# Choice of split key steps in the second attention layer, and when the range checks start

A Trainium2 kernel in Tile, reviewed for correctness before it was run.

## The reference

~~~python
import numpy as np
import jax
import jax.numpy as jnp
def _softmax(x, axis=-1):
    return jax.nn.softmax(x, axis=axis)
def _gelu(x):
    return jax.nn.gelu(x, approximate=True)
def _silu(x):
    return jax.nn.silu(x)
def _sigmoid(x):
    return jax.nn.sigmoid(x)
def _layernorm(x, axis=-1, eps=1e-5):
    m = jnp.mean(x, axis=axis, keepdims=True)
    v = jnp.var(x, axis=axis, keepdims=True)
    return (x - m) / jnp.sqrt(v + eps)
def _scatter_add(tgt, idx, src, axis=0):
    return tgt.at[idx].add(src)
def _segment_sum(src, seg, n):
    return jax.ops.segment_sum(src, seg, n)
kernel_name = 'mk_conv_seq_d2_conv_nhwc256_a2aab9'
def setup_inputs(seed: int = 0):
    np.random.seed(seed)
    _w = jnp.asarray
    def _rec_inputs():
        import jax
        import jax.numpy as jnp
        _gk = jax.random.key(seed)
        x = -0.0002928 + 1 * jax.random.normal(jax.random.fold_in(_gk, 1), (4, 64, 64, 256), jnp.float32)
        return x
    x = _rec_inputs()
    def _L0_conv_setup():
        import jax, jax.numpy as jnp
        import numpy as np
        C = 256
        CQK = C // 8
        key = jax.random.key(seed)
        ks = jax.random.split(key, 8)
        B, H, W = (4, 64, 64)
        inputs = jax.random.normal(ks[0], (B, H, W, C), dtype=jnp.float32)
        s = 1.0 / np.sqrt(C)
        Wq = jax.random.normal(ks[1], (C, CQK), dtype=jnp.float32) * s
        bq = jnp.zeros((CQK,), dtype=jnp.float32)
        Wk = jax.random.normal(ks[2], (C, CQK), dtype=jnp.float32) * s
        bk = jnp.zeros((CQK,), dtype=jnp.float32)
        Wv = jax.random.normal(ks[3], (C, C), dtype=jnp.float32) * s
        bv = jnp.zeros((C,), dtype=jnp.float32)
        gamma = jnp.float32(0.7)
        return {'inputs': inputs, 'Wq': Wq, 'bq': bq, 'Wk': Wk, 'bk': bk, 'Wv': Wv, 'bv': bv, 'gamma': gamma}
    _L0_conv_all = _L0_conv_setup()
    _L0_conv_in = {k: v for k, v in _L0_conv_all.items() if k in ('Wq', 'bq', 'Wk', 'bk', 'Wv', 'bv', 'gamma', )}
    del _L0_conv_all
    def _L1_conv_setup():
        import jax, jax.numpy as jnp
        import numpy as np
        B, H, W, C = (4, 64, 64, 256)
        CQK, CV = (C // 8, C // 2)
        key = jax.random.key(seed)
        ks = jax.random.split(key, 5)
        s = lambda cin: 1.0 / np.sqrt(cin)
        return {'x': jax.random.normal(ks[0], (B, H, W, C), jnp.float32), 'Wf': jax.random.normal(ks[1], (C, CQK), jnp.float32) * s(C), 'bf': jnp.zeros((CQK,), jnp.float32), 'Wg': jax.random.normal(ks[2], (C, CQK), jnp.float32) * s(C), 'bg': jnp.zeros((CQK,), jnp.float32), 'Wh': jax.random.normal(ks[3], (C, CV), jnp.float32) * s(C), 'bh': jnp.zeros((CV,), jnp.float32), 'Wo': jax.random.normal(ks[4], (CV, C), jnp.float32) * s(CV), 'bo': jnp.zeros((C,), jnp.float32)}
    _L1_conv_all = _L1_conv_setup()
    _L1_conv_in = {k: v for k, v in _L1_conv_all.items() if k in ('Wf', 'bf', 'Wg', 'bg', 'Wh', 'bh', 'Wo', 'bo', )}
    del _L1_conv_all
    return {
        "x": x,
        "L0_conv_Wq": _L0_conv_in["Wq"],
        "L0_conv_bq": _L0_conv_in["bq"],
        "L0_conv_Wk": _L0_conv_in["Wk"],
        "L0_conv_bk": _L0_conv_in["bk"],
        "L0_conv_Wv": _L0_conv_in["Wv"],
        "L0_conv_bv": _L0_conv_in["bv"],
        "L0_conv_gamma": _L0_conv_in["gamma"],
        "L1_conv_Wf": _L1_conv_in["Wf"],
        "L1_conv_bf": _L1_conv_in["bf"],
        "L1_conv_Wg": _L1_conv_in["Wg"],
        "L1_conv_bg": _L1_conv_in["bg"],
        "L1_conv_Wh": _L1_conv_in["Wh"],
        "L1_conv_bh": _L1_conv_in["bh"],
        "L1_conv_Wo": _L1_conv_in["Wo"],
        "L1_conv_bo": _L1_conv_in["bo"],
    }
def reference(x, L0_conv_Wq, L0_conv_bq, L0_conv_Wk, L0_conv_bk, L0_conv_Wv, L0_conv_bv, L0_conv_gamma, L1_conv_Wf, L1_conv_bf, L1_conv_Wg, L1_conv_bg, L1_conv_Wh, L1_conv_bh, L1_conv_Wo, L1_conv_bo):
    import jax
    import jax.numpy as jnp
    def _L0_conv_ref(inputs, Wq, bq, Wk, bk, Wv, bv, gamma):
        import jax, jax.numpy as jnp
        import numpy as np
        C = 256
        CQK = C // 8
        B, H, W, Cin = inputs.shape
        N = H * W
        x = inputs.reshape(B, N, Cin)
        q = x @ Wq + bq
        k = x @ Wk + bk
        v = x @ Wv + bv
        energy = jnp.einsum('bnd,bmd->bnm', q, k)
        attn = jax.nn.softmax(energy, axis=-1)
        x_out = jnp.einsum('bnm,bmc->bnc', attn, v)
        out = gamma * x_out.reshape(B, H, W, Cin) + inputs
        return out
    def _L1_conv_ref(x, Wf, bf, Wg, bg, Wh, bh, Wo, bo):
        import jax, jax.numpy as jnp
        import numpy as np
        B, H, W, C = (4, 64, 64, 256)
        CQK, CV = (C // 8, C // 2)
        b, h, w, c = x.shape
        hw = h * w
        xt = x.reshape(b, hw, c)
        f = xt @ Wf + bf
        g = xt @ Wg + bg
        v = xt @ Wh + bh
        s = jnp.einsum('bqd,bkd->bqk', g, f)
        beta = jax.nn.softmax(s, axis=-1)
        o = jnp.einsum('bqk,bkd->bqd', beta, v)
        o = o @ Wo + bo
        return x + o.reshape(b, h, w, c)
    def _gn(v, G=32, eps=1e-5):
        B_, H_, W_, C_ = v.shape
        g = v.reshape(B_, H_, W_, G, C_ // G)
        m = jnp.mean(g, axis=(1, 2, 4), keepdims=True)
        s = jnp.var(g, axis=(1, 2, 4), keepdims=True)
        return ((g - m) / jnp.sqrt(s + eps)).reshape(v.shape)
    def _ln_c(v, eps=1e-6):
        m = jnp.mean(v, axis=-1, keepdims=True)
        s = jnp.var(v, axis=-1, keepdims=True)
        return (v - m) / jnp.sqrt(s + eps)
    def _ln_t(v, eps=1e-5):
        m = jnp.mean(v, axis=-1, keepdims=True)
        s = jnp.var(v, axis=-1, keepdims=True)
        return (v - m) / jnp.sqrt(s + eps)
    def _to_tokens(v):
        B_, H_, W_, C_ = v.shape
        return v.reshape(B_, H_ * W_, C_)
    def _from_tokens(t, like):
        return t.reshape(like.shape)
    x = _L0_conv_ref(x, L0_conv_Wq, L0_conv_bq, L0_conv_Wk, L0_conv_bk, L0_conv_Wv, L0_conv_bv, L0_conv_gamma)
    x = _L1_conv_ref(x, L1_conv_Wf, L1_conv_bf, L1_conv_Wg, L1_conv_bg, L1_conv_Wh, L1_conv_bh, L1_conv_Wo, L1_conv_bo)
    return x
~~~

## The kernel before

This version read memory that it had not written, or went out of bounds:

~~~text
RuntimeError: Attempt to read data for sbuf tensor size_468 (id: 99) accessed memory that's uninitialized
~~~

Parts that the change does not touch are left out, as marked.

~~~python
from contextlib import ExitStack
import concourse.bass as bass
import concourse.tile as tile
from concourse import mybir
from concourse.masks import make_identity
from concourse._compat import with_exitstack
F32 = mybir.dt.float32
F32R = mybir.dt.float32r
I32 = mybir.dt.int32
AF = mybir.ActivationFunctionType
ALU = mybir.AluOpType
AX = mybir.AxisListType
P = 128
QB = 512
QB0 = 256
NT = QB // P
S = 32
DOWN = 2.0**-13
EPS = 2.0**-12
UP = 2.0**12
AHEAD = 3
OUT_AT = "5a 6b 11a 12b 13b 14b"
FIRST_OUT_AT = "2a 3a 5a 5b 5b 6b"
LATE_OUT_AT = "9b 10b 12b"
MOVED_AT = 1
KEEP, AHEAD_OF = 3, 1.0
Q_AHEAD = 6
VALUES_FROM = {7: 7 * 16 + 5, 6: 6 * 16 + 9}
VALUES_AT = [(0, ())] + [(2 * j - 2, (3, 7)) for j in range(1, 6)] + [(10, (1, 5, 9)), (13, (1, 5, 9))]
WIDE = 8
MANUAL_FROM = 8
SEEN_FROM, SEEN_EVERY = 17, 6
SPLIT1 = (0, 2, 4, 5, 7, 9, 10, 12, 14)
MOVED_LAST = (2, 3, 4, 5, 6, 7, 8)
WHOLE_LAST = (12, 14)
MOVED_IMAGE = (2, 3, 5, 6, 8, 9, 11, 12)
MOVED_SUMS = (3, 5, 7, 9, 11, 14)
SUM_MIN, SUM_MAX, VALUE_MAX, GAMMA_MAX = 2.0**-64, 2.0**96, 2.0**16, 2.0**14
def general_path(tc, x, w0, w1, wo, bo, gamma, out):
    nc = tc.nc
    B, N, C = x.shape
    NCC, NB, NI = C // P, N // QB, N // (2 * P)
    D = w0[0].shape[1]
    CV = (w0[4].shape[1], w1[4].shape[1])
    with ExitStack() as ctx:
        const = ctx.enter_context(tc.tile_pool(name="g_const", bufs=1))
        data = ctx.enter_context(tc.tile_pool(name="g_data", bufs=1))
        work = ctx.enter_context(tc.tile_pool(name="g_work", bufs=2))
        ps_st = ctx.enter_context(tc.tile_pool(name="g_ps_st", bufs=2, space=bass.MemoryType.PSUM))
        ps_acc = ctx.enter_context(tc.tile_pool(name="g_ps_acc", bufs=1, space=bass.MemoryType.PSUM))
        ps_side = ctx.enter_context(tc.tile_pool(name="g_ps_side", bufs=2, space=bass.MemoryType.PSUM))
        ident = const.tile([P, P], F32, name="g_ident")
        make_identity(nc, ident)
        ones = const.tile([P, P], F32, name="g_ones")
        nc.vector.memset(ones, 1.0)
        sel = const.tile([P, P], F32, name="g_sel")
        nc.vector.memset(sel, 0.0)
        for g in (D, 64 + D):
            nc.vector.memset(sel[:, g : g + 1], -1.0)
        wq, wk, bq, bk, wv, bv = [], [], [], [], [], []
        for l, (q_w, q_b, k_w, k_b, v_w, v_b) in enumerate((w0, w1)):
            for w_list, b_list, w_dram, b_dram, extra, what in (
                (wq, bq, q_w, q_b, 0.0, "q"),
                (wk, bk, k_w, k_b, 1.0, "k"),
            ):
                w_sb = const.tile([P, NCC, P], F32, name=f"g_w{what}{l}")
                nc.vector.memset(w_sb, 0.0)
                b_sb = const.tile([P, 1], F32, name=f"g_b{what}{l}")
                nc.vector.memset(b_sb, 0.0)
                for g in (0, 64):
                    nc.vector.memset(b_sb[g + D : g + D + 1, :], extra)
                    nc.sync.dma_start(w_sb[:, :, g : g + D], w_dram.rearrange("(c p) d -> p c d", p=P))
                    nc.sync.dma_start(b_sb[g : g + D, :], b_dram.rearrange("(d o) -> d o", o=1))
                w_list.append(w_sb)
                b_list.append(b_sb)
            v_sb = const.tile([P, NCC, CV[l]], F32, name=f"g_wv{l}")
            nc.sync.dma_start(v_sb, v_w.rearrange("(c p) d -> p c d", p=P))
            wv.append(v_sb)
            vb_sb = const.tile([P, CV[l]], F32, name=f"g_bv{l}")
            nc.sync.dma_start(vb_sb, v_b.partition_broadcast(P))
            bv.append(vb_sb)
        wo_sb = const.tile([P, C], F32, name="g_wo")
        nc.sync.dma_start(wo_sb, wo)
        bo_sb = const.tile([P, C], F32, name="g_bo")
        nc.sync.dma_start(bo_sb, bo.partition_broadcast(P))
        gamma_sb = const.tile([P, 1], F32, name="g_gamma")
        nc.sync.dma_start(gamma_sb, gamma.partition_broadcast(P))
        def side_psum(name):
            return ps_side.tile([P, QB], F32, tag="g_side", name=name)
        with tc.For_i(0, B, 1, name="g_images") as b:
            xT = []
            for j in range(NB):
                x_nat = work.tile([P, NT, C], F32, tag="g_x_nat", name=f"g_x_nat_{j}")
                src = x[bass.ds(b, 1), j * QB : (j + 1) * QB, :].rearrange("b (t p) c -> p (b t) c", p=P)
                nc.sync.dma_start(x_nat, src)
                xT.append(data.tile([P, NCC, QB], F32, tag="g_xT", bufs=NB, name=f"g_xT_{j}"))
                for c in range(NCC):
                    ps = side_psum(f"g_psx_{j}_{c}")
                    for t in range(NT):
                        nc.tensor.transpose(ps[:, t * P : (t + 1) * P], x_nat[:, t, c * P : (c + 1) * P], ident)
                    nc.vector.tensor_copy(xT[j][:, c, :], ps)
            for l in range(2):
                q_t, k_t, v_t = [], [], []
                for j in range(NB):
                    for dst, w_sb, b_sb, what in ((q_t, wq[l], bq[l], "q"), (k_t, wk[l], bk[l], "k")):
                        dst.append(data.tile([P, QB], F32, tag=f"g_{what}", bufs=NB, name=f"g_{what}_{l}_{j}"))
                        ps = side_psum(f"g_ps{what}_{l}_{j}")
                        for c in range(NCC):
                            nc.tensor.matmul(ps, w_sb[:, c, :], xT[j][:, c, :], start=(c == 0), stop=(c == NCC - 1))
                        nc.scalar.activation(dst[j], ps, AF.Identity, bias=b_sb)
                    v_t.append(data.tile([P, NT, CV[l]], F32, tag=f"g_v{l}", bufs=NB, name=f"g_v_{l}_{j}"))
                    for t in range(NT):
                        ps = side_psum(f"g_psv_{l}_{j}_{t}")[:, : CV[l]]
                        for c in range(NCC):
                            tok = slice(t * P, (t + 1) * P)
                            nc.tensor.matmul(
                                ps, xT[j][:, c, tok], wv[l][:, c, :], start=(c == 0), stop=(c == NCC - 1)
                            )
                        nc.vector.tensor_add(v_t[j][:, t, :], ps, bv[l])
                for j in range(NB):
                    m8 = work.tile([P, NT, NB], F32, tag="g_m8", name=f"g_m8_{l}_{j}")
                    diag = work.tile([P, NT, P], F32, tag="g_diag", name=f"g_diag_{l}_{j}")
                    for t in range(NT):
                        for kb in range(NB):
                            h = slice(64 * (kb % 2), 64 * (kb % 2) + 64)
                            ps = side_psum(f"g_psm_{l}_{j}_{t}_{kb}")
                            nc.tensor.matmul(
                                ps, q_t[j][h, t * P : (t + 1) * P], k_t[kb][h, :], start=True, stop=True
                            )
                            nc.vector.reduce_max(m8[:, t, kb : kb + 1], ps, axis=AX.X)
                        m = work.tile([P, 1], F32, tag="g_m", name=f"g_m_{l}_{j}_{t}")
                        nc.vector.reduce_max(m, m8[:, t, :], axis=AX.X)
                        nc.vector.tensor_scalar(diag[:, t, :], ident, m, None, ALU.mult)
                    ps = side_psum(f"g_psr_{l}_{j}")
                    nc.tensor.matmul(ps, sel, diag.rearrange("p t q -> p (t q)"), start=True, stop=True)
                    nc.vector.tensor_add(q_t[j], q_t[j], ps)
                    acc = ps_acc.tile([P, NCC, QB], F32, tag="g_acc", name=f"g_acc_{l}_{j}")
                    p_sum = work.tile([P, 2, QB], F32, tag="g_p_sum", name=f"g_p_sum_{l}_{j}")
                    for i in range(NI):
                        st = ps_st.tile([P, 2, QB], F32, tag="g_st", name=f"g_st_{l}_{j}_{i}")
                        for g in range(2):
                            kt = 2 * i + g
                            h = slice(64 * g, 64 * g + 64)
                            col = (kt % NT) * P
                            nc.tensor.matmul(
                                st[:, g, :], k_t[kt // NT][h, col : col + P], q_t[j][h, :], start=True, stop=True
                            )
                        p = work.tile([P, 2, QB], F32, tag="g_p", name=f"g_p_{l}_{j}_{i}")
                        nc.scalar.activation(p, st, AF.Exp)
                        if i == 0:
# ... lines 151 to 153 left out
                        for c in range(CV[l] // P):
                            for g in range(2):
                                kt = 2 * i + g
                                nc.tensor.matmul(
# ... lines 158 to 160 left out
                                    start=(kt == 0),
                                    stop=(kt == 2 * NI - 1),
                                )
                    ps = side_psum(f"g_pss_{l}_{j}")
                    for g in range(2):
                        nc.tensor.matmul(ps, ones, p_sum[:, g, :], start=(g == 0), stop=(g == 1))
                    r = work.tile([P, QB], F32, tag="g_r", name=f"g_r_{l}_{j}")
                    nc.vector.reciprocal(r, ps)
                    o_sb = work.tile([P, NCC, QB], F32, tag="g_o", name=f"g_o_{l}_{j}")
# ... lines 170 to 175 left out
                    y = work.tile([P, NT, C], F32, tag="g_y", name=f"g_y_{j}")
# ... lines 177 to 188 left out
def fast_path(ctx: ExitStack, tc: tile.TileContext, x, w0, w1, wo, bo, gamma, out, off):
    nc = tc.nc
    B, N, C = x.shape
    NCC = C // P
    NB = N // QB
    D = w0[0].shape[1]
    CV = (w0[4].shape[1], w1[4].shape[1])
    W = C + 2
    ROW = C + 4
    assert C == 2 * P and CV == (C, P) and D == 32 and N % QB == 0
    G = (4, 2)
    NQ = (N // QB0, N // QB)
    NI = (N // (G[0] * P), N // (G[1] * P))
    NS = QB0 // P
    NH = N // QB0
    split = [[l == 0 or i in SPLIT1 for i in range(NI[l])] for l in range(2)]
    V1 = NI[1] - sum(split[1])
    PER_LAYER = NQ[0] * NI[0]
    PER_IMAGE = 2 * PER_LAYER
    assert NQ[1] * NI[1] == PER_LAYER
    const = ctx.enter_context(tc.tile_pool(name="const", bufs=1))
    data = ctx.enter_context(tc.tile_pool(name="data", bufs=1))
    work = ctx.enter_context(tc.tile_pool(name="work", bufs=2))
    dram = ctx.enter_context(tc.tile_pool(name="dram", bufs=1, space=bass.MemoryType.DRAM))
    ps_main = ctx.enter_context(tc.tile_pool(name="ps_main", bufs=1, space=bass.MemoryType.PSUM))
    ps_side = ctx.enter_context(tc.tile_pool(name="ps_side", bufs=2, space=bass.MemoryType.PSUM))
    turned = {}
    def load_squares(key, tokens):
        t = work.tile([P, NCC, QB0], F32, tag="squares", bufs=2, name="squares_" + "_".join(map(str, key)))
# ... lines 218 to 229 left out
    LEAD_BUFS = sum(split[1])
    LEAD = V1 // NS
    def load_first(h):
        if h < NH:
            tiles = []
            for n in range(h * NS, (h + 1) * NS):
                tiles.append(data.tile([P, C], F32, tag="v1", bufs=V1, name=f"x_nat_{n}"))
                nc.sync.dma_start(tiles[-1], x[0, n * P : (n + 1) * P, :])
            rows[0, 0, h] = (tiles, ident)
    ident = work.tile([P, NT, QB0], F32, tag="moved", bufs=1, name="ident")[:, 0, :P]
# ... lines 240 to 242 left out
    ident_dram = dram.tile([P, P], F32, name="ident_dram")
    nc.sync.dma_start(ident_dram, ident)
    ones = const.tile([P, 1], F32, name="ones")
    nc.vector.memset(ones, 1.0)
    quarters = const.tile([P, NT], F32, name="quarters")
# ... lines 248 to 250 left out
    inverse = const.tile([P, 2, N // P], F32, name="inverse")
    seen_v = const.tile([P, 2, NH], F32, name="seen_v")
    down = const.tile([P, 1], F32, name="down")
# ... lines 254 to 256 left out
    bv1 = const.tile([P, 1], F32, name="bv1")
    gamma_sb = const.tile([P, 1], F32, name="gamma")
    wo_sb = const.tile([P, C], F32, name="wo")
    for l, (q_w, q_b, k_w, k_b, v_w, v_b) in enumerate((w0, w1)):
        queue = (nc.scalar, nc.gpsimd)[l]
        w_sb = work.tile([P, NCC, 2 * D], F32, tag="small", bufs=4, name=f"wqk_whole{l}")
        b_sb = const.tile([P, 1], F32, name=f"bqk{l}")
# ... lines 264 to 266 left out
        w_parts = const.tile([P, NCC, 4 * D], F32R, name=f"wqk{l}")
# ... lines 268 to 272 left out
        v_sb = const.tile([P, NCC, CV[l]], F32, name=f"wv{l}")
# ... lines 274 to 278 left out
    def side_psum(name):
        return ps_side.tile([P, QB], F32, tag="side", name=name)
    v0 = []
    for j in range(NB):
        forms = {}
        for what, col in (("h", 1.0), ("l", 0.0), ("d", -EPS)):
            t = const.tile([P, NT, ROW], F32R, tag=f"v0{what}_{j}", name=f"v0{what}_{j}")
# ... lines 286 to 289 left out
    bias = dram.tile([2, C], F32, name="bias")
    def bias_unit():
        rows = work.tile([P, C], F32, tag="small", bufs=4, name="bias_v")
# ... lines 293 to 295 left out
        wide_bias = work.tile([P, P], F32, tag="small", bufs=4, name="wide_bias")
# ... lines 297 to 300 left out
        rows = work.tile([P, C], F32, tag="small", bufs=4, name="bias_o")
# ... lines 302 to 308 left out
    now = [-1]
    def put(n, slot, *stages):
        todo.setdefault((n, slot), []).extend(stages)
    def lead_psum(key, name, tag):
        if key < (0, 0, 2 * AHEAD):
            return ps_main.tile([P, QB], F32, tag=tag, name=name)
        return side_psum(name)
    def transpose_stages(b, l, h):
        key = (b, l, h)
        lead = b == l == 0 and h % 2 == 1
        def turn():
            tag = "v1_parts" if lead else "xT"
            xT[key] = data.tile([P, NCC, QB0], F32, tag=tag, bufs=LEAD_BUFS if lead else 1, name=f"xT_{b}_{l}_{h}")
# ... lines 322 to 332 left out
        def cut():
            x_parts[key] = [
                (data if lead else work).tile(
# ... lines 336 to 349 left out
    def qk_stages(b, l, h):
# ... lines 351 to 367 left out
        def take():
            t["parts"] = data.tile(
# ... lines 370 to 381 left out
        def rest():
            parts = t["parts"]
            nc.vector.tensor_sub(parts[bottom, :], parts[bottom, :].bitcast(F32), parts[top, :].bitcast(F32))
            if part == 0:
                qk_dram[b, l, j] = dram.tile([2, 2, D, QB], F32, name=f"qk_dram_{b}_{l}_{j}")
# ... lines 387 to 395 left out
    def v_stages(b, l, h):
# ... lines 397 to 414 left out
        def take():
            ps = t["ps"]
            seen = seen_v[:, l, h : h + 1]
            if cut_v:
# ... lines 419 to 421 left out
                else:
                    v = data.tile([P, 3 * NS, P], F32R, tag="v1_parts", bufs=sum(split[1]), name=f"v_{b}_{h}")
                    t["forms"] = [v[:, n * NS : (n + 1) * NS, :] for n in range(3)]
                    v_t[b, h] = dict(zip("hld", t["forms"]))
                if b == B - 1 and h in WHOLE_LAST and l == 1:
                    v_whole[h] = (
                        const.tile([P, G[1], P], F32, tag=kept_whole, name=f"v_whole_{h}")
                        if h == NH - 2
                        else work.tile([P, G[1], P], F32, tag="moved", bufs=1, name=f"v_whole_{h}")
# ... lines 431 to 433 left out
                if b == l == 0:
                    put(SEEN_FROM + SEEN_EVERY * h, "b", lambda: look(t["forms"][0], seen))
                else:
                    nc.scalar.activation(t["forms"][1], ps, AF.Abs, accum_out=seen)
            else:
                v_t[b, h] = data.tile([P, G[1], P], F32, tag="v1", bufs=V1, name=f"v_{b}_{h}")
# ... lines 440 to 452 left out
    def load_q(b, l, j, cols=slice(0, QB), parts=None):
        if (b, l, j) not in q_t:
            q_t[b, l, j] = data.tile([P, QB], F32R, tag="q", bufs=2, name=f"q_{b}_{l}_{j}")
        parts = qk_dram[b, l, j].bitcast(F32R) if parts is None else parts
        load_rows(q_t[b, l, j][:, cols], parts, 0, (0, 0, 1, 1))
    def load_k(b, l, j, cols=slice(0, QB), parts=None):
        if (b, l, j) not in k_t:
            k_t[b, l, j] = data.tile([P, QB], F32R, tag="k", bufs=NB, name=f"k_{b}_{l}_{j}")
# ... lines 461 to 464 left out
    moved_until, in_slot = [0.0, 0.0], {}
    last_block = B * PER_IMAGE - NI[1]
    free_at = {n: -1.0 for n in range(WIDE)}
    free_at.update({(j, what): -1.0 for j in (NB - 2, NB - 1) for what in "hld"})
# ... lines 469 to 471 left out
    def wide(name, until, dtype=F32):
        step = now[0] % PER_IMAGE - PER_LAYER
        until_step = until - (now[0] - now[0] % PER_IMAGE) - PER_LAYER
        def may_have(k):
            if isinstance(k, int):
# ... lines 477 to 487 left out
        if isinstance(which, str):
            return const.tile([P, NT, QB0], dtype, tag=which, name=name)
        if not isinstance(which, int):
            return v0[which[0]][which[1]][:, :, :C]
        return work.tile([P, NT, QB0], dtype, tag=f"wide{which}", bufs=1, name=name)
    def small(name):
        return work.tile([P, C], F32, tag="small", bufs=4, name=name)
    class Step:
        def __init__(self, b, l, j, i):
            self.n = b * PER_IMAGE + l * PER_LAYER + j * NI[l] + i
            self.b, self.l, self.j, self.i = b, l, j, i
            self.first, self.last = i == 0, i == NI[l] - 1
            self.split = split[l][i]
            self.of_last = self.n >= last_block
# ... lines 502 to 506 left out
        def scores(self):
            b, l, j, i = self.b, self.l, self.j, self.i
            n = 2 * QB // G[l]
            q0 = j * n % QB
            index = j * NI[1] + i
            in_pair = index > 0 and index % 2 == 0 if l == 1 else b > 0 and j == i == 0
            tag = "pair" if in_pair else "st"
            st = ps_main.tile([P, G[l], n], F32, tag=tag, name=f"st_{self.key}")
# ... lines 515 to 534 left out
        def move_sum(self):
            b, j, i = self.b, self.j, self.i
            if self.l == 1 and i in self.moved:
                order, both = self.moved.index(i), 1 + self.late
                if order < both:
                    tag = accumulators[2 * (j % 2) + order] if self.late else "moved"
                    pool = const if self.late else work
                    moved_sums[b, j, order] = pool.tile(
# ... lines 543 to 559 left out
        def add_up(self, p_sum):
            if self.l == 0 or self.i in self.moved:
                return
            kept = [i for i in range(NI[1]) if i not in self.moved]
            if self.i == kept[0]:
                first_p.append(self.p)
# ... lines 566 to 583 left out
        def products_second(self, acc, parts, halves=(slice(0, QB // QB0),), between=None):
            v = v_t[self.b, self.i]
            if self.of_last and self.i in v_whole:
                v = v_whole[self.i]
            last_split = max(i for i in SPLIT1 if not (self.of_last and i in WHOLE_LAST))
            for part in parts:
                p, v_part, which, first, last = {
                    "h": lambda: (self.high, v["h"], 0, self.i == SPLIT1[0], False),
                    "l": lambda: (self.low, v["l"], 0, False, self.i == last_split),
                    "d": lambda: (self.d, v["d"], 1, False, False),
# ... lines 594 to 609 left out
    def take_first(b, j, acc, o, s):
        o.append(work.tile([P, W], F32, tag="o", name=f"o_{b}_{j}_{s}"))
        nc.scalar.activation(o[s], acc[2 * s][:, :W], AF.Copy, scale=1.0 + EPS)
    def end_first(b, j, acc, o, n_next):
# ... lines 614 to 618 left out
        def residual(s):
            def issue():
                n = j * NS + s
                g = work.tile([P, 1], F32, tag="g", name=f"g_{key}_{s}")
# ... lines 623 to 630 left out
                if part == 0 and s == 0:
                    x1_dram[b, jj] = dram.tile([QB, C], F32, name=f"x1_dram_{b}_{jj}")
# ... lines 633 to 637 left out
        if j < NQ[0] - 1:
            put(n_next + 1, "b", residual(0))
            put(n_next + 2, "b", residual(1))
        else:
            put(n_next, "a", residual(0))
            put(n_next, "b", residual(1))
    def take_first_two(b, j, acc):
        o = []
        for h in range(QB // QB0):
            o.append(work.tile([P, W], F32, tag="o", name=f"o_{b}_{j}_{h}"))
            nc.scalar.activation(o[h][:, :QB0], acc[0][:, h * QB0 : (h + 1) * QB0], AF.Copy, scale=1.0 + EPS)
        return o
    def end_second(b, j, acc, p_sum, o, n_next):
# ... lines 651 to 654 left out
        def fold():
            sums[0] = data.tile([P, QB], F32, tag="xT", bufs=1, name=f"sums_{key}")
# ... lines 657 to 664 left out
        def store():
            held["dram"] = dram.tile([P, QB], F32, name=f"sums_dram_{key}")
            nc.sync.dma_start(held["dram"], sums[0])
        def gather():
            held["rows"] = data.tile([P, NT, P], F32, tag="xT", bufs=1, name=f"rows_{key}")
# ... lines 670 to 702 left out
        if wait:
            put(n_next + MOVED_AT, "b", lambda: later_sums.append((1.15, n_next + 3, add_moved, None)))
            put(n_next + MOVED_AT, "b", lambda: later_sums.append((0.6, n_next + 4, fold, f"p_sum_{b}_{j}")))
        else:
            put(n_next, "b", add_moved)
            put(n_next + 1, "b", fold)
        out_at = out_at.split()
        put_all(n_next, " ".join(out_at[:-3]), (store, gather, add_rows))
        count_at, *outputs_at = [int(at[:-1]) for at in out_at[-3:]]
        put(n_next + count_at, "b", count)
        put(n_next + count_at + 1, "a", divide)
        for h, at in enumerate(outputs_at):
            multiply, give = output(h)
            put(n_next + at, "b", multiply)
            put(n_next + at + 1, "b", give)
    ending = {}
    def load_last_rows():
        ending["x"] = []
        for h in range(QB // QB0):
            t = work.tile([P, NS, C], F32, tag="squares", bufs=2, name=f"x_last_{h}")
# ... lines 723 to 725 left out
    def last_sums(p_sum):
        for p in (steps[-2].p, moved_sums[B - 1, NQ[1] - 1, 0], steps[-1].p):
            nc.vector.tensor_add(p_sum, p_sum, p)
        ending["sums"] = sums = data.tile([P, QB], F32, tag="xT", bufs=1, name="sums_last")
        nc.vector.tensor_add(sums.rearrange("p (a n) -> p a n", n=QB0), p_sum[:, :NS, :], p_sum[:, NS:, :])
    def last_denominators():
        ps = side_psum("ps_last")
        for t in range(NT):
            nc.tensor.matmul(
                ps[:, t : t + 1], ending["sums"][:, t * P : (t + 1) * P], ones[:, :1], start=True, stop=True
            )
        nc.vector.reciprocal(inverse[:, 1, -NT:], ps[:, :NT])
        in_range(inverse[:, 1, -NT:])
        nc.vector.tensor_scalar(low, size, 1.0, None, ALU.is_lt)
    def count_off():
        count = side_psum("count")[:1, :1]
        nc.tensor.matmul(count, ones, low, start=True, stop=True)
        nc.scalar.copy(off, count)
    def last_outputs(acc, o):
        halves = range(QB // QB0)
        ps = [ps_main.tile([P, 2, QB], F32, tag=("st", "pair")[h], name=f"pso_last_{h}") for h in halves]
        count_off()
        for h in halves:
            nc.vector.tensor_add(o[h][:, :QB0], o[h][:, :QB0], acc[1][:, h * QB0 : (h + 1) * QB0])
            for s in range(NS):
                nc.tensor.matmul(ps[h][:, s, :C], o[h][:, s * P : (s + 1) * P], wo_sb, start=True, stop=True)
        for t in range(NT):
            n = N // P - NT + t
            h, s = divmod(t, NS)
            y = ending["x"][t]
            nc.vector.scalar_tensor_tensor(y, ps[h][:, s, :C], inverse[:, 1, n : n + 1], y, ALU.mult, ALU.add)
            row = N - QB + t * P
            (nc.sync, nc.scalar)[h].dma_start(out[B - 1, row : row + P, :], y)
    def run(stages):
        for u in stages:
            u()
    x_res = {}
    lead = [project_stages(0, 0, h) for h in range(2 * AHEAD)]
    run([u for x in lead[:2] for u in x[0]])
    for h in range(2 * AHEAD):
        run(lead[h][1] + lead[h][2])
        run([u for x in lead[h + 2 : h + 3] for u in x[0]])
    steps = [Step(b, l, j, i) for b in range(B) for l in range(2) for j in range(NQ[l]) for i in range(NI[l])]
    where = {(s.b, s.l, s.j, s.i): n for n, s in enumerate(steps)}
    def put_all(n, at, stages):
        for where, stage in zip(at.split(), stages):
            put(n + int(where[:-1]), where[-1], stage)
    def put_half(n, b, h, at):
        (turn, cut, rest), qk, v = project_stages(b, 1, h)
        load = nothing if h == NH - 1 else lambda: load_squares((b, 1, h), x1_rows(b, h))
        put_all(n, at, (load, turn, cut, rest, qk[0], qk[1], qk[2], qk[3], qk[4], v[0], v[1], v[2]))
    def put_next(n, b, h, at):
        (turn, cut, rest), qk, v = project_stages(b, 0, h)
        def keep():
            turn()
            xT_dram[b, h] = dram.tile([P, NCC, QB0], F32, name=f"xT_dram_{b}_{h}")
            nc.sync.dma_start(xT_dram[b, h], xT[b, 0, h])
        load = lambda: load_half(b, h)
        put_all(n, at, (load, keep, cut, rest, qk[0], qk[1], qk[2], qk[3], qk[4]))
    def put_values(m, b, h):
        v = v_stages(b, 0, h)
        def fetch():
            xT[b, 0, h] = work.tile([P, NCC, QB0], F32, tag="squares", bufs=2, name=f"xT_again_{b}_{h}")
            nc.sync.dma_start(xT[b, 0, h], xT_dram[b, h])
        put(m - 3, "a", fetch)
        put(m, "b", v[0])
        put(m + 1, "a", v[1])
        put(m + 1, "b", v[2])
    idents = {}
    def load_ident(b):
        idents[b] = work.tile([P, P], F32, tag="ident", bufs=1, name=f"ident_{b}")
        nc.sync.dma_start(idents[b], ident_dram)
    def plan(n, b, l, j):
        if l == 0 and j == NQ[0] // 2:
            put(n, "b", lambda: load_ident(b))
        if l == 0 and j >= 1:
            put_half(n, b, j - 1, "3b 5b 5b 6b 7b 8a 8b 8b 9b 8b 9a 11b")
            if b + 1 < B:
                put_next(n, b + 1, j - 1, "0b 1b 1b 2b 3b 4a 4b 4b 5b")
        if l == 1:
            if j == 0:
                put_half(n, b, NH - 1, "2b 3a 3b 4a 5b 6a 6b 6b 7a 7b 8a 8b")
            if b + 1 < B:
                if j == 0:
                    put_next(n, b + 1, NH - 1, "9b 11a 11b 12a 13b 14a 14b 14b 15b")
                else:
                    first, at = VALUES_AT[j]
                    for k, m in enumerate(at):
                        put_values(n + m, b + 1, first + k)
    def x1_rows(b, h):
        jj, part = divmod(h, QB // QB0)
        return x1_dram[b, jj][part * QB0 : (part + 1) * QB0, :]
    steps[0].scores()
    steps[1].scores()
    steps[0].cut_low()
    beyond = Step(B, 0, 0, 0)
    beyond.scores, beyond.split = nothing, False
    keys = [(b, l, j) for b in range(B) for l in range(2) for j in range(NB)][NB:]
    acc, p_sum, o = None, None, []
    tensor_clock, vector_clock = 0.0, 0.0
    put(1, "b", bias_unit)
    size = const.tile([P, 1], F32, name="size")
    low = const.tile([P, 1], F32, name="low")
    def in_range(sums_inverse):
        n = sums_inverse.shape[-1]
        good = small("good")[:, :n]
        nc.vector.tensor_scalar(good, sums_inverse, 1.0 / SUM_MAX, None, ALU.is_ge)
        nc.vector.scalar_tensor_tensor(good, sums_inverse, 1.0 / SUM_MIN, good, ALU.is_le, ALU.mult)
        nc.vector.tensor_reduce(low, good, AX.X, ALU.min)
        nc.vector.tensor_mul(size, size, low)
    def sizes():
        nc.vector.tensor_mul(size, gamma_sb, gamma_sb)
        nc.vector.tensor_scalar(size, size, GAMMA_MAX**2, None, ALU.is_le)
    def seen_values(l):
        good = small("good")[:, :NH]
        nc.vector.tensor_scalar(good, seen_v[:, l, :], VALUE_MAX, None, ALU.is_le)
        nc.vector.tensor_reduce(low, good, AX.X, ALU.min)
        nc.vector.tensor_mul(size, size, low)
    put(PER_LAYER - NI[0], "b", sizes)
    for b in range(B):
        put(b * PER_IMAGE + PER_LAYER - 12, "b", lambda: seen_values(0))
        put(b * PER_IMAGE + PER_LAYER + 5, "b", lambda: in_range(inverse[:, 0, :]))
        put(b * PER_IMAGE + PER_LAYER + NI[1] + 6, "b", lambda: seen_values(1))
        if b < B - 1:
            put((b + 1) * PER_IMAGE + NI[0] + 2, "b", lambda: in_range(inverse[:, 1, :]))
    put(last_block + 12, "b", lambda: in_range(inverse[:, 1, :-NT]))
    put(last_block + 10, "b", load_last_rows)
    for n, s in enumerate(steps):
        if s.first:
            plan(n, s.b, s.l, s.j)
    ordered = ExitStack()
    for n, s in enumerate(steps):
        now[0] = n
        b, l, j = s.b, s.l, s.j
        if n == last_block:
            tc.mark_branch_hint_location("in_range", "LikelyTaken", mybir.ALL_ENGINES)
        if n == MANUAL_FROM:
            ordered.enter_context(tc.manual_schedule())
        if s.first:
            o = []
            acc = [ps_main.tile([P, QB], F32, tag=f"acc{a}", name=f"acc{a}_{b}_{l}_{j}") for a in range(2)]
            if l == 0:
                pair = ps_main.tile([P, 2, QB], F32, tag="pair", name=f"acc_pair_{b}_{j}")
                acc += [pair[:, a, :] for a in range(2)]
            if l == 1:
                p_sum = wide(f"p_sum_{b}_{j}", n + NI[1] + MOVED_AT + 2.5)
        if l == 0 and s.i == NI[0] - 3:
            x_res[b, j] = []
            for t in range(NS):
                x_res[b, j].append(small(f"x_res_{b}_{j}_{t}"))
                row = (j * NS + t) * P
                nc.sync.dma_start(x_res[b, j][t], x[b, row : row + P, :])
                nc.sync.dma_start(out_rows(b, j, t), bias[1, :].partition_broadcast(P))
        if l == 0 and s.i == NI[0] - 2:
            for t in range(NS):
                nc.gpsimd.dma_start(x_res[b, j][t], bias[0, :].partition_broadcast(P), accum_op=ALU.add)
        ahead = steps[n + Q_AHEAD] if n + Q_AHEAD < len(steps) else None
        if ahead is not None and ahead.first:
            k = (ahead.b, ahead.l, ahead.j * (QB0, QB)[ahead.l] // QB)
            if k not in q_t:
                load_q(*k)
        if b == l == j == 0 and s.i == 5:
            load_q(0, 0, 0, slice(QB0, QB), qk_dram[0, 0, 0].bitcast(F32R)[:, :, :, QB0:])
        after, later = (steps[n + k] if n + k < len(steps) else beyond for k in (1, 2))
        early = []
        if b == l == j == 0 and s.i + AHEAD < NB:
            early = [project_stages(0, 0, 2 * (s.i + AHEAD) + k) for k in range(2)]
            run([u for x in early for u in x[0]])
        run(todo.pop((n, "a"), []))
        s.move_sum()
        if l == 0:
            s.cut_both()
            after.cut_low()
        else:
            cost = 1.9 if s.split else 2.2
            tensor_clock += cost + 1.7 * (b + 1 < B and s.i in (3, 7)) + 0.86 * (j > 0 and s.i in (13, 14))
            vector_clock = max(vector_clock, tensor_clock - cost)
            s.cut_both()
            after.cut_low()
            vector_clock += 1.15 * (s.split + after.split)
            if n < len(steps) - 2:
                s.add_up(p_sum)
        if l == 1:
            if n == len(steps) - 2:
                while later_sums:
                    later_sums.pop(0)[2]()
                last_sums(p_sum)
            if s.last:
                o = take_first_two(b, j, acc)
            if s.first and j == 0:
                s.products_second(acc, ("h", "l"))
            later.scores()
            run(todo.pop((n, "b"), []))
            while later_sums and (later_sums[0][1] <= n or vector_clock + later_sums[0][0] <= tensor_clock + AHEAD_OF):
                took, _, issue, _ = later_sums.pop(0)
                issue()
                vector_clock += took
            behind = steps[n - 1] if not s.first and steps[n - 1].split else None
            if s.last and behind:
                behind.products_second(acc, ("d",))
            if n == len(steps) - 1:
                halves = [slice(k, k + 1) for k in range(QB // QB0)]
                s.products_second(acc, ("whole",), halves, last_denominators)
            elif not (s.first and j == 0):
                s.products_second(acc, ("h", "l") if s.split else ("whole",))
            if not s.last and behind:
                behind.products_second(acc, ("d",))
            if n == len(steps) - 1:
                last_outputs(acc, o)
            elif s.last:
                vector_clock += 0.8
                end_second(b, j, acc, p_sum, o, n + 1)
        else:
            for half, what in ((0, "h"), (0, "l"), (1, "h"), (1, "l")) if s.first or s.last else ((0, "h"), (1, "h"), (0, "l"), (1, "l")):
                s.products_first(acc, half, what)
                if s.last and what == "l":
                    take_first(b, j, acc, o, half)
            if early:
                run([u for x in early for u in x[1] + x[2]])
            later.scores()
            run(todo.pop((n, "b"), []))
            for half in (0, 1):
                s.products_first(acc, half, "d")
            if s.last:
                end_first(b, j, acc, o, n + 1)
        over = (min(s.i + 2, NI[l] - 1) + 1) * G[l] // NT if j == NQ[l] - 1 else 0
        while keys and stored.get(keys[0], n + 1) <= n and (keys[0][:2] == (b, l) or keys[0][2] < over):
            load_k(*keys.pop(0))
    for k in sorted(todo):
        run(todo[k])
    ordered.close()
def tile_two_attention_layers(tc: tile.TileContext, *args):
    nc = tc.nc
    with tc.tile_pool(name="flag", bufs=1) as pool:
        off = pool.tile([1, 1], I32, name="off")
        fast_path(tc, *args, off)
# ... lines 962 to 966 left out
_INS = [
# ... lines 968 to 971 left out
def kernel(**inputs):
# ... lines 973 to 977 left out
    for name in _INS:
# ... lines 979 to 982 left out
        a[name] = nc.dram_tensor(f"in_{name}", v.shape, mybir.dt.from_np(v.dtype), kind="ExternalInput").ap()
    shape = inputs["x"].shape
    out = nc.dram_tensor("out", shape, F32, kind="ExternalOutput").ap()
# ... lines 986 to 1001 left out
~~~

## The change

The kernel runs two attention layers over four images as a hand-placed sequence of steps. In the second layer, some key steps use value products split into fp32r parts and the others use plain fp32. This version splits every even step, eight of sixteen, so that split and whole steps alternate and VectorE has less cutting to do. It also places the stage that initialises `size`, the running range-check result, ahead of the first stage that multiplies into it.

~~~diff
--- before.py
+++ after.py
@@ -29,9 +29,9 @@
 VALUES_AT = [(0, ())] + [(2 * j - 2, (3, 7)) for j in range(1, 6)] + [(10, (1, 5, 9)), (13, (1, 5, 9))]
 WIDE = 8
 MANUAL_FROM = 8
 SEEN_FROM, SEEN_EVERY = 17, 6
-SPLIT1 = (0, 2, 4, 5, 7, 9, 10, 12, 14)
+SPLIT1 = (0, 2, 4, 6, 8, 10, 12, 14)
 MOVED_LAST = (2, 3, 4, 5, 6, 7, 8)
 WHOLE_LAST = (12, 14)
 MOVED_IMAGE = (2, 3, 5, 6, 8, 9, 11, 12)
 MOVED_SUMS = (3, 5, 7, 9, 11, 14)
@@ -840,9 +840,9 @@
         good = small("good")[:, :NH]
         nc.vector.tensor_scalar(good, seen_v[:, l, :], VALUE_MAX, None, ALU.is_le)
         nc.vector.tensor_reduce(low, good, AX.X, ALU.min)
         nc.vector.tensor_mul(size, size, low)
-    put(PER_LAYER - NI[0], "b", sizes)
+    put(PER_LAYER - 14, "b", sizes)
     for b in range(B):
         put(b * PER_IMAGE + PER_LAYER - 12, "b", lambda: seen_values(0))
         put(b * PER_IMAGE + PER_LAYER + 5, "b", lambda: in_range(inverse[:, 0, :]))
         put(b * PER_IMAGE + PER_LAYER + NI[1] + 6, "b", lambda: seen_values(1))
~~~

## The check

The check is the build for the chip, then a run in the instruction-level simulator with its race detector on. The run must end, and the outputs must be finite and agree with the reference within bounds. The ways it can end:

A. it passes
B. a data race: two accesses to the same memory (SBUF, PSUM or DRAM) that nothing orders, a PSUM bank conflict among them
C. a semaphore race: a wait that different increments can meet, or an increment or clear that is not ordered with a wait and can change what the wait sees
D. deadlock or hang: instructions wait on each other for ever, whether the build finds the cycle, the simulator stops, or the run times out
E. NaN or inf turns up in an output or on the way
F. wrong values: finite, but they differ from the reference by more than the check allows
G. a read of memory that was never written or still holds another tile's data, or an access out of bounds
H. the build refuses the kernel: no space, an operand or instruction that the hardware rules do not allow, or a check of the builder such as low-precision accumulation
I. the chip stops the program with an error

## The review, before the run

**Constants.** For N = 4096: `NI` = (8, 16), `NQ` = (16, 8), `PER_LAYER` = 128, `PER_IMAGE` = 256, `NS` = 2, `NH` = 16.

**The earlier fault.** `sizes` was placed at 128 − 8 = 120. `seen_values(0)` runs `tensor_mul(size, size, low)` at 128 − 12 = 116, so it read `size` before any write. `sizes` now sits at 114 "b". From step 8 the code is inside `manual_schedule`, so 114 precedes 116 on VectorE. The next users of `size`, at 133, 150 and 266, all come later. `sizes` reads only `gamma_sb` and takes no `small` slot.

**Other inputs of the checks.** The earlier run stopped at 116, so these later places deserve a look.
- `seen_v[:, 0, h]` for image 0 is written by `look` at 17 + 6h, at the latest 107. This is safe at 116.
- `inverse[:, 0, :]`: the last residuals are put at 128 "a" and "b", and it is read at 133.
- `seen_v[:, 1, h]`: the last half goes through `put_half(n, b, NH - 1, …)`, whose value stages end at 136, and it is read at 150. `seen` is taken above `if cut_v`. The whole branch's use of it is in lines left out, and `SPLIT1` only changes which halves take that branch.
- `inverse[:, 1, :]`: read at 266. If the image's last block uses `FIRST_OUT_AT`, its divide comes at 262.
- `low` is written by `tensor_reduce` before each `tensor_mul(size, size, low)`.

**Slots derived from `SPLIT1`.**
- `V1` goes from 7 to 8 and `sum(split[1])` from 9 to 8. Tag "v1" is 8 × 1 KB and "v1_parts" is 8 × 3 KB. That is 32 KB per partition against 34 KB before, so space shrinks.
- An image needs eight whole halves (odd) and eight split halves (even), which fit exactly. The next image's first half is taken around step 273, after the last product of the previous image.
- `LEAD` = 8 // 2 = 4, so the prefetch holds 4 × 2 = 8 tiles of "v1". A fifth load waits for transposes that do not depend on it, so there is no cycle.
- Lead halves borrow "v1_parts". In program order, half h+2 starts after the products of half h, so few of these tiles live together. Losing one buffer does not close a cycle.

**Accumulation flags.** Step 0 is still split and opens `acc[0]` (`self.i == SPLIT1[0]`). Step 1 is still whole, before the first "d" part. `last_split` is still 14, and 10 in the last block because `WHOLE_LAST` = (12, 14) remains inside `SPLIT1`. Step 15 is whole, so the "d" of step 14 is issued before the final whole product, as before. `v_whole[12]` and `v_whole[14]` are still made inside `if cut_v`.

**Least trusted place: `wide`.** Its choice of slot is partly hidden, and a tile taken too early under `manual_schedule` would be a cycle. The tightest stretch is late in an image, when the v0 tiles of blocks 6 and 7 have been handed back (`VALUES_FROM`, 105 and 117) and eight slots remain.

The old list had adjacent splits (4, 5) and (9, 10), where the "d" tile of one step lives beside all the parts of the next. The new list never has two splits in a row. The step 12–14 pattern, common to both lists, now simply repeats.

VectorE's modelled load per block falls as well. Cuts cost 8 × 2 × 1.15 = 18.4 and the sums of the ten kept steps at most 11.5, so the two together at most 29.9 against at least 32.8 of TensorE time. The old figures for the two were at most 32.2 against at least 32.5. Pending sums therefore leave sooner, and the old, harder pattern built.

**PSUM.** Tags "st", "pair", "acc0", "acc1" and "side" do not depend on `SPLIT1`.

**Numerics.** One more step uses fp32 products, so accuracy does not fall. Sums of exponentials stay far inside `SUM_MIN` and `SUM_MAX` for such inputs. If the flag were raised anyway, `general_path` is there to recompute the result.

Chances: A 76%, B 3%, C 1%, D 6%, E 1%, F 4%, G 4%, H 4%, I 1%.

Forecast: A

## The result

The version passed the check.

## Why

**The read that failed before.** The earlier run stopped on `size_468`. The stage `sizes` makes the first write of `size`. It was put at `PER_LAYER - NI[0]`, which is 128 − 8 = 120. The stage `seen_values(0)` of image 0 is put at 128 − 12 = 116 and runs `nc.vector.tensor_mul(size, size, low)`, so the read came four steps before the write.

The line is now `put(PER_LAYER - 14, "b", sizes)`, which gives 114. `MANUAL_FROM = 8` means that both stages lie in the hand-ordered stretch. `run(todo.pop((n, "b"), []))` empties slot 114 before slot 116. Slot 116 would also have held, because `sizes` is put before the loop that puts `seen_values`. Slot 117 would have failed with the same read (not run). The change to `SPLIT1` moves neither number, so it is not what cured this fault.

**Reads beyond step 116.** The earlier run stopped in the last instruction of the stage at 116. That stage reads `seen_v[:, 0, :]` just before, so that read had already been made; for the later ones only the passing run speaks.
- `seen_v[:, 0, :]` of image 0 is filled by `put(SEEN_FROM + SEEN_EVERY * h, "b", ...)`, at the latest 17 + 6·15 = 107.
- The value stages of the last half in layer 1 end at 128 + 8 = 136, and `seen_values(1)` runs at 150.
- `inverse[:, 1, :]` is read at 266. With `FIRST_OUT_AT` the divide of image 0's last block falls at 262, and with `OUT_AT` it would fall at 269. The line that chooses is left out. The clean run is the evidence that the bytes were written in time.

**Accumulators under the new list.** The "h" entry of `products_second` opens `acc[0]` where `self.i == SPLIT1[0]`, and that is still step 0. The "d" entry never opens a group, since its flag is `False`. Step 1 is still whole, and its product is issued ahead of the "d" of step 0. Had step 1 become split, a "d" would have been the first product aimed at `acc[1]` (not run).

`last_split` is 14, or 10 in the last block. Both come before step 15, where `take_first_two` reads `acc[0]`.

**Slots.** `V1` becomes 16 − 8 = 8 and `LEAD_BUFS` becomes 8. One layer of an image has eight whole and eight split halves, so every half has a slot. The bytes per partition are 8 × 1 KB plus 8 × 3 KB, 32 KB against 34 KB before.

The odd halves of the first image borrow "v1_parts". The start-up code runs `run(lead[h][1] + lead[h][2])` before the first stages of half `h + 2`, which keeps few of these tiles alive at once.

The list has no neighbouring split steps, where the old one had (4, 5) and (9, 10). The "d" of a split step is used one step later, beside a whole step, so `wide` probably has less to hold at once; the lines that cut the parts are left out.

**What stays open.** Half of `wide` and the choice of `split` in the last block are left out. That no cycle over slots exists is shown by the run and not by the lines. The run also does not show whether the compared values came from `fast_path` or from a recomputation by `general_path`, because the lines that use `off` are left out.

## On a chip

Nothing shown ran on a chip. The Trainium skill's page "ScalarE: Activation LUTs" gives a measured `exp` error of up to 165 ULP, and nothing shown says whether the simulator reproduces it or rounds fp32r products as the chip does. The PSUM page of the skill says that a kernel inherits the written-bits left by the previous one, so every group's opening flag, some of them in lines left out, matters there.

## The review in hindsight

The forecast was right. The deciding step was to set the two slots side by side: "`sizes` was placed at 128 − 8 = 120. `seen_values(0)` runs `tensor_mul(size, size, low)` at 128 − 12 = 116". It then went on to the later users of `size`, `seen_v` and `inverse`, since a run that stops at its first bad read proves nothing about the next one. Recounting `V1`, `LEAD_BUFS` and `last_split` from the new list closed the edit to `SPLIT1` as far as the printed lines allow.

One sum was incomplete. The VectorE load of "29.9 against at least 32.8" leaves out `vector_clock += 0.8` at the end of a block and, where `wait` holds, the 1.15 and 0.6 of the two stages put into `later_sums`. With them, and with nine sums issued for the ten kept steps (10.35, since the first step only goes into `first_p`), the new list comes to about 31.3 and the old one to about 33.6. Those two stages fall in blocks with `j > 0`, where `tensor_clock` gets 2 × 0.86 more: at least 34.5 for the new list and 34.2 for the old. So both lists stay below the TensorE time, the new one by more. The conclusion stands, and in the printed lines these figures steer when pending sums are issued.

The review left `wide` as the place of least trust, which was fair given how much of it is left out.

## What to carry to other kernels

When stages are placed by step number, compare the number of the first write of each running value with the number of every read, and read the numbers first; within one slot the order of the `put` calls decides. After a run that stopped on an unwritten read, check each later read too, because that run never reached it. When a list such as `SPLIT1` changes, recompute everything derived from it: slot counts, the step that opens an accumulator, and the last step before it is read.
